# A change to a kernel

A Trainium2 kernel in Tile for eight cores. Each change is traced through the code before it is run; then its result is given, and at the end why.

## The inputs

From the reference program:

~~~python
kernel_name = 'mk_adaln_d1_jaxref_r8_571bf2'
~~~

The reference program's inputs, by name, type and shape, before any split over the cores:

~~~text
L0_attn_X: bfloat16 [4, 256, 256]
L0_attn_W_in: bfloat16 [768, 256]
L0_attn_b_in: bfloat16 [768]
L0_attn_W_out: bfloat16 [256, 256]
L0_attn_b_out: bfloat16 [256]
L0_ffn_router_w: bfloat16 [8, 256]
L0_ffn_Wg: bfloat16 [8, 704, 256]
L0_ffn_Wu: bfloat16 [8, 704, 256]
L0_ffn_Wd: bfloat16 [8, 256, 704]
L0_c: bfloat16 [4, 256]
L0_wmod: bfloat16 [256, 1536]
~~~

## The kernel

This version passes the check below. Lines that stand in the diff are not repeated here, as marked.

~~~python
# ... lines 1 to 10 stand in the diff
AX = ("core_a", "core_b")
def input_shard_spec():
    return {
        "L0_attn_X": (AX, None, None),
        "L0_c": (AX, None),
        "L0_ffn_Wg": ("hbm", None, None),
# ... lines 17 to 29 stand in the diff
    X, C = ins["L0_attn_X"], ins["L0_c"]
    W_in, b_in = ins["L0_attn_W_in"], ins["L0_attn_b_in"]
    W_out, b_out = ins["L0_attn_W_out"], ins["L0_attn_b_out"]
# ... lines 33 to 72 stand in the diff
                t = sb.tile([128, 2, 1408], BF, name=f"{nm}T{p}")
                nc.sync.dma_start(out=t[:], in_=W[2 * p:2 * p + 2].rearrange("e f d -> (e f) d"),
                                  transpose=True)
                lst.append(t)
            for q in range(2):
                e = 2 * p + q
                t = sb.tile([128, 6, 256], BF, name=f"wdT{e}")
                src = Wd[e]
# ... lines 81 to 335 stand in the diff
            for i in range(6):
                if q == 0:
# ... lines 338 to 399 stand in the diff
~~~

## The check

Each version is built for the chip and then run in the instruction-level simulator with its race detector on. The run must end, and the outputs must be finite and agree with the reference within bounds. A version can fail by a data race, a semaphore race, a deadlock, NaN or inf, wrong values, a read of memory that it has not written, or a refusal by the build. The simulator fills memory that was never written with NaN and refuses most reads of bytes that still belong to an earlier tile. Tile gives a tile its slot at its first write; tiles of one tag take their slots in the order in which the code first writes them, while other ready work may be reordered; a deadlock over slots is found when the kernel is built.

## Change 1, to the kernel above

~~~diff
--- before.py
+++ after.py
@@ -1,10 +1,9 @@
 import numpy as np
-import ml_dtypes
 import concourse.bass as bass
 from concourse import mybir
-from concourse.masks import make_identity
 from concourse.replica_groups import get_cc_xor_peer_info
 BF = mybir.dt.bfloat16
+FH = mybir.dt.float16
 F32 = mybir.dt.float32
 ACTF = mybir.ActivationFunctionType
 ALU = mybir.AluOpType
@@ -17,13 +16,14 @@
         "L0_ffn_Wu": ("hbm", None, None),
         "L0_ffn_Wd": ("hbm", None, None),
     }
-def _rope_tables():
+def _tables():
     inv = 1.0 / 10000.0 ** (np.arange(0, 128, 2, dtype=np.float64) / 128.0)
     fr = np.repeat(np.arange(256, dtype=np.float64)[:, None] * inv[None, :], 2, axis=1)
-    cos, sin = np.cos(fr), np.sin(fr)
+    sign = np.tile([-1.0, 1.0], 64)[None, :]
+    cos, sin = np.cos(fr), np.sin(fr) * sign
     tok = lambda t: t.reshape(2, 128, 128).transpose(1, 0, 2).reshape(128, 256)
-    cat = np.concatenate([tok(cos), tok(sin), cos.T, sin.T], axis=1)
-    return cat.astype(ml_dtypes.bfloat16)
+    cat = np.concatenate([np.eye(128), tok(cos), tok(sin), cos.T, sin.T], axis=1)
+    return cat.astype(np.float16)
 def kernel(tc, ins, outs):
     nc = tc.nc
     out = outs[0]
@@ -33,40 +33,43 @@
     RW, Wg, Wu, Wd, WM = (ins["L0_ffn_router_w"], ins["L0_ffn_Wg"], ins["L0_ffn_Wu"],
                           ins["L0_ffn_Wd"], ins["L0_wmod"])
     V, S, G, T = nc.vector, nc.scalar, nc.gpsimd, nc.tensor
-    tables = nc.inline_tensor(_rope_tables(), name="rope_tables")
+    tables = nc.inline_tensor(_tables(), name="const_tables")
+    ET = mybir.EngineType
     with (
         tc.sbuf_pool(name="sb", bufs=1) as sb,
         tc.sbuf_pool(name="wk", bufs=3) as wk,
         tc.psum_pool(name="ps", bufs=6) as psp,
         tc.psum_pool(name="acc", bufs=2) as accp,
+        tc.manual_schedule(engines={ET.PE, ET.Activation, ET.DVE, ET.Pool, ET.SP}),
     ):
         def ps(shape, dt=F32, name="ps"):
             return psp.tile(shape, dt, name=name, tag="ps")
+        def swap(ap):
+            return bass.AP(ap.tensor, ap.offset + 1, [*list(ap.ap)[:-1], [2, ap.shape[-1] // 2], [-1, 2]])
         x = sb.tile([128, 2, 256], BF, name="x")
         nc.sync.dma_start(out=x[:], in_=X[0].rearrange("(a p) d -> p a d", p=128))
-        cc_ = sb.tile([128, 2], BF, name="ccol")
-        with nc.allow_non_contiguous_dma(reason="256 element conditioning vector"):
-            G.dma_start(out=cc_[:], in_=C[0].rearrange("(k p) -> p k", p=128))
+        ccol = sb.tile([128, 2], BF, name="ccol")
+        bocol = sb.tile([128, 2], BF, name="bocol")
+        brow = sb.tile([1, 768], BF, name="brow")
+        rw = sb.tile([8, 256], BF, name="rw")
+        with nc.allow_non_contiguous_dma(reason="256 element vectors"):
+            G.dma_start(out=ccol[:], in_=C[0].rearrange("(k p) -> p k", p=128))
+            G.dma_start(out=brow[:], in_=b_in[:].rearrange("(o n) -> o n", o=1))
+            G.dma_start(out=bocol[:], in_=b_out[:].rearrange("(k p) -> p k", p=128))
+        tab = sb.tile([128, 1152], FH, name="tab")
+        S.dma_start(out=tab[:], in_=tables[:, :])
         wmA = sb.tile([128, 2, 768], BF, name="wmA")
         wmB = sb.tile([128, 2, 768], BF, name="wmB")
         WMr = WM.rearrange("(k p) n -> p k n", p=128)
-        nc.scalar.dma_start(out=wmA[:], in_=WMr[:, :, 0:768])
+        nc.sync.dma_start(out=wmA[:], in_=WMr[:, :, 0:768])
         winT = sb.tile([128, 2, 768], BF, name="winT")
         nc.sync.dma_start(out=winT[:], in_=W_in[:, :], transpose=True)
-        tab = sb.tile([128, 4, 256], BF, name="tab")
-        nc.scalar.dma_start(out=tab[:], in_=tables[:, :].rearrange("p (a d) -> p a d", a=4))
-        brow = sb.tile([1, 768], BF, name="brow")
-        G.dma_start(out=brow[:], in_=b_in[:].rearrange("(o n) -> o n", o=1))
-        worow = sb.tile([1, 256], BF, name="worow")
-        G.dma_start(out=worow[:], in_=b_out[:].rearrange("(o n) -> o n", o=1))
         woutT = sb.tile([128, 2, 256], BF, name="woutT")
         nc.sync.dma_start(out=woutT[:], in_=W_out[:, :], transpose=True)
-        nc.scalar.dma_start(out=wmB[:], in_=WMr[:, :, 768:1536])
-        rw = sb.tile([8, 256], BF, name="rw")
-        G.dma_start(out=rw[:], in_=RW[:, :])
-        rwo = sb.tile([4, 256], BF, name="rwo")
+        S.dma_start(out=wmB[:], in_=WMr[:, :, 768:1536])
         pid = G.partition_id()
-        G.dma_start(out=rwo[:], in_=RW[bass.ds((pid % 2) * 4, 4), :])
+        G.dma_start(out=rw[0:4], in_=RW[bass.ds((pid % 2) * 4, 4), :])
+        G.dma_start(out=rw[4:8], in_=RW[bass.ds(4 - (pid % 2) * 4, 4), :])
         wgT, wuT, wdT = [], [], []
         for p in range(2):
             for (lst, W, nm) in ((wgT, Wg, "wg"), (wuT, Wu, "wu")):
@@ -81,255 +84,189 @@
                 src = bass.AP(src.tensor, src.offset - 64 * q, [[704, 256], [1, 768]])
                 nc.sync.dma_start(out=t[:], in_=src, transpose=True)
                 wdT.append(t)
-        ident = sb.tile([128, 128], BF, name="ident")
-        identf = sb.tile([128, 128], F32, name="identf")
-        make_identity(nc, ident[:])
-        G.tensor_copy(identf[:], ident[:])
-        ones = sb.tile([128, 128], BF, name="ones")
+        ident = tab[:, 0:128]
+        ones = sb.tile([128, 128], FH, name="ones")
         V.memset(ones[:], 1.0)
-        onesr = sb.tile([1, 256], BF, name="onesr")
+        onesr = sb.tile([1, 256], FH, name="onesr")
         V.memset(onesr[:], 1.0)
-        recv = sb.tile([128, 8, 512], BF, name="recv")
         mhalf = sb.tile([128, 2], F32, name="mhalf")
         V.memset(mhalf[:], -0.5)
-        def ln_stats(src, name):
-            st = sb.tile([128, 2, 6], F32, name=name + "st")
-            mv = sb.tile([128, 2, 2], F32, name=name + "mv")
-            rs = sb.tile([128, 2], F32, name=name + "rs")
-            nm = sb.tile([128, 2], F32, name=name + "nm")
-            for a in range(2):
-                V.bn_stats(st[:, a], src[:, a])
-                V.bn_aggr(mv[:, a], st[:, a])
-                V.tensor_scalar(rs[:, a:a + 1], mv[:, a, 1:2], 1e-5, None, ALU.add)
-                G.tensor_tensor(rs[:, a:a + 1], rs[:, a:a + 1], mhalf[:, 0:1], ALU.pow)
-                V.scalar_tensor_tensor(nm[:, a:a + 1], mv[:, a, 0:1], -1.0, rs[:, a:a + 1],
-                                       ALU.mult, ALU.mult)
-            return mv, rs, nm
-        mv1, rs1, nm1 = ln_stats(x, "l1")
-        xh = sb.tile([128, 2, 256], BF, name="xh")
-        V.tensor_scalar(xh[:, 0], x[:, 0], rs1[:, 0:1], nm1[:, 0:1], ALU.mult, ALU.add)
-        S.activation(xh[:, 1], x[:, 1], ACTF.Identity, bias=nm1[:, 1:2], scale=rs1[:, 1:2])
-        xhf = sb.tile([128, 2, 256], F32, name="xhf")
-        for a in range(2):
-            G.tensor_scalar(xhf[:, a], x[:, a], rs1[:, a:a + 1], nm1[:, a:a + 1], ALU.mult, ALU.add)
+        recvs = [sb.tile([128, 8, 128], F32, name=f"recv{a}") for a in range(2)]
+        recv = [r[:].bitcast(BF) for r in recvs]
+        for a in range(2):
+            V.memset(recvs[a][:], 0.0)
+        junk_ps = accp.tile([128, 512], F32, name="junk_ps", tag="oacc")
+        def warm(n, cols=512):
+            for _ in range(n):
+                T.matmul(junk_ps[:, 0:cols], ones[:],
+                         ones[:].unsqueeze(1).to_broadcast([128, cols // 128, 128]), start=True, stop=True)
+        warm(8)
         sf = sb.tile([128, 2], F32, name="sf")
-        S.activation(sf[:], cc_[:], ACTF.Silu)
-        shi = sb.tile([128, 2], BF, name="shi")
-        V.tensor_copy(shi[:], sf[:])
-        slo = sb.tile([128, 2], BF, name="slo")
-        V.tensor_tensor(slo[:], sf[:], shi[:], ALU.subtract)
-        sB = sb.tile([128, 2, 2, 128], BF, name="sB")
-        for h, s_ in enumerate((shi, slo)):
-            for k in range(2):
-                G.tensor_copy(sB[:, h, k], s_[:, k:k + 1].to_broadcast([128, 128]))
-        mc_ps = ps([128, 4], name="mcA")
-        for j in range(4):
-            for k in range(2):
-                T.matmul(mc_ps[:, j:j + 1], wmA[:, k, j * 128:(j + 1) * 128], shi[:, k:k + 1],
-                         start=(k == 0), stop=(k == 1))
-        mc1 = sb.tile([128, 4], F32, name="mc1")
-        V.tensor_copy(mc1[:, 0:2], mc_ps[:, 0:2])
-        V.tensor_scalar(mc1[:, 2:4], mc_ps[:, 2:4], 1.0, None, ALU.add)
-        tr = ps([128, 2, 256], BF, name="tr1")
-        for k in range(2):
-            for a in range(2):
-                T.transpose(tr[:, k, a * 128:(a + 1) * 128], xh[:, a, k * 128:(k + 1) * 128], ident[:])
-        hT = sb.tile([128, 2, 256], BF, name="hT")
+        S.activation(sf[:], ccol[:], ACTF.Silu)
+        shl = sb.tile([128, 2, 2], FH, name="shl")
+        S.copy(shl[:, :, 0], sf[:])
+        st1 = sb.tile([128, 2, 6], F32, name="st1")
+        mv1 = sb.tile([128, 2, 2], F32, name="mv1")
+        rs1 = sb.tile([128, 2], F32, name="rs1")
+        for a in range(2):
+            V.bn_stats(st1[:, a], x[:, a])
+        for a in range(2):
+            V.bn_aggr(mv1[:, a], st1[:, a])
+        V.tensor_scalar(rs1[:], mv1[:, :, 1], 1e-5, None, ALU.add)
+        G.tensor_tensor(rs1[:], rs1[:], mhalf[:], ALU.pow)
+        V.tensor_tensor(shl[:, :, 1], sf[:], shl[:, :, 0], ALU.subtract)
+        def mod_cols(w, name):
+            p_ = ps([128, 6], name=name)
+            for j in range(6):
+                for k in range(2):
+                    for h in range(2):
+                        T.matmul(p_[:, j:j + 1], w[:, k, j * 128:(j + 1) * 128], shl[:, k, h:h + 1],
+                                 start=(j + k + h == 0), stop=(j == 5 and k + h == 2))
+            return p_
+        def clamp(src, name):
+            mag = sb.tile([128, 2], F32, name=name + "mag")
+            sg = sb.tile([128, 2], F32, name=name + "sg")
+            V.tensor_scalar(mag[:], src, 0.25, None, ALU.max)
+            V.tensor_scalar(sg[:], src, -1.0, 0.25, ALU.mult, ALU.max)
+            V.tensor_tensor(mag[:], mag[:], sg[:], ALU.max)
+            V.tensor_scalar(sg[:], src, 0.0, 2.0, ALU.is_ge, ALU.mult)
+            V.scalar_tensor_tensor(mag[:], sg[:], -1.0, mag[:], ALU.add, ALU.mult)
+            return mag
+        mcA_ps = mod_cols(wmA, "mcA")
+        xh = sb.tile([128, 2, 256], FH, name="xh")
+        mc1 = sb.tile([128, 6], F32, name="mc1")
+        S.copy(mc1[:], mcA_ps[:])
+        for a in range(2):
+            V.tensor_scalar(xh[:, a], x[:, a], mv1[:, a, 0:1], rs1[:, a:a + 1], ALU.subtract, ALU.mult)
+        V.tensor_scalar(mc1[:, 2:4], mc1[:, 2:4], 1.0, None, ALU.add)
+        kvs = [ps([128, 512], name=f"kv{a}") for a in range(2)]
+        q1_ps = ps([128, 2, 256], name="q1")
+        q2_ps = ps([128, 256], name="q2")
+        for a in range(2):
+            T.matmul(kvs[a][:], onesr[:, 0:128], brow[:, 256:768], start=True, stop=False)
+        T.matmul(q1_ps[:, 0], brow[:, 0:128], onesr[:], start=True, stop=False)
+        T.matmul(q1_ps[:, 1], swap(brow[:, 0:128]), onesr[:], start=False, stop=False)
+        T.matmul(q2_ps[:], brow[:, 128:256], onesr[:], start=True, stop=False)
+        tr = ps([128, 2, 256], FH, name="tr1")
+        for a in range(2):
+            for k in range(2):
+                T.transpose(tr[:, k, a * 128:(a + 1) * 128], xh[:, a, k * 128:(k + 1) * 128], ident)
+        hT = sb.tile([128, 2, 256], FH, name="hT")
         V.tensor_scalar(hT[:, 0], tr[:, 0], mc1[:, 2:3], mc1[:, 0:1], ALU.mult, ALU.add)
         S.activation(hT[:, 1], tr[:, 1], ACTF.Identity, bias=mc1[:, 1:2], scale=mc1[:, 3:4])
-        wrT = sb.tile([128, 2, 2, 64, 2], BF, name="wrT")
-        brr = sb.tile([1, 2, 64, 2], BF, name="brr")
-        for i, off in enumerate((0, 256)):
-            src = winT[:, :, off:off + 128].rearrange("p k (i two) -> p k i two", two=2)
-            G.tensor_scalar(wrT[:, i, :, :, 0], src[:, :, :, 1], -1.0, None, ALU.mult)
-            G.tensor_copy(wrT[:, i, :, :, 1], src[:, :, :, 0])
-            srb = brow[:, off:off + 128].rearrange("p (i two) -> p i two", two=2)
-            G.tensor_scalar(brr[:, i, :, 0], srb[:, :, 1], -1.0, None, ALU.mult)
-            G.tensor_copy(brr[:, i, :, 1], srb[:, :, 0])
-        wrT_ = wrT[:].rearrange("p q k i two -> p q k (i two)")
-        brr_ = brr[:].rearrange("p q i two -> p q (i two)")
-        kv0 = ps([128, 512], name="kv0")
-        kv1 = ps([128, 512], name="kv1")
-        kvs = (kv0, kv1)
-        kr_ps = ps([128, 2, 128], name="kr")
-        for a in range(2):
-            T.matmul(kvs[a][:], onesr[:, 0:128], brow[:, 256:768], start=True, stop=False)
-            T.matmul(kr_ps[:, a], onesr[:, 0:128], brr_[:, 1], start=(a == 0), stop=False)
         for a in range(2):
             for k in range(2):
                 T.matmul(kvs[a][:], hT[:, k, a * 128:(a + 1) * 128], winT[:, k, 256:768],
                          start=False, stop=(k == 1))
-            for k in range(2):
-                T.matmul(kr_ps[:, a], hT[:, k, a * 128:(a + 1) * 128], wrT_[:, 1, k],
-                         start=False, stop=(k == 1 and a == 1))
-        q1_ps = ps([128, 2, 256], name="q1")
-        q2_ps = ps([128, 256], name="q2")
-        T.matmul(q1_ps[:, 0], brow[:, 0:128], onesr[:], start=True, stop=False)
-        T.matmul(q1_ps[:, 1], brr_[:, 0], onesr[:], start=False, stop=False)
-        T.matmul(q2_ps[:], brow[:, 128:256], onesr[:], start=True, stop=False)
         for k in range(2):
             T.matmul(q1_ps[:, 0], winT[:, k, 0:128], hT[:, k], start=False, stop=False)
-            T.matmul(q1_ps[:, 1], wrT_[:, 0, k], hT[:, k], start=False, stop=(k == 1))
+            T.matmul(q1_ps[:, 1], swap(winT[:, k, 0:128]), hT[:, k], start=False, stop=(k == 1))
+        for k in range(2):
             T.matmul(q2_ps[:], winT[:, k, 128:256], hT[:, k], start=False, stop=(k == 1))
+        ga = clamp(mc1[:, 4:6], "ga")
+        gabo = sb.tile([128, 2], F32, name="gabo")
+        V.tensor_tensor(gabo[:], ga[:], bocol[:], ALU.mult)
+        dg = sb.tile([128, 2, 128], FH, name="dg")
+        dgb = sb.tile([128, 2, 128], FH, name="dgb")
+        for k in range(2):
+            V.tensor_scalar(dg[:, k], ident, ga[:, k:k + 1], None, ALU.mult)
+        for k in range(2):
+            S.activation(dgb[:, k], ident, ACTF.Copy, scale=gabo[:, k:k + 1])
+        gr_ps = ps([128, 256], name="gr_ps")
+        T.matmul(gr_ps[:], ones[:], dg[:].rearrange("p k d -> p (k d)"), start=True, stop=True)
+        mcB_ps = mod_cols(wmB, "mcB")
+        x2_ps = ps([128, 2, 256], name="x2")
+        T.matmul(x2_ps[:], ident, x[:], start=True, stop=False)
+        for a in range(2):
+            T.matmul(x2_ps[:, a], ones[:], dgb[:].rearrange("p k d -> p (k d)"), start=False, stop=False)
+            for k in range(2):
+                T.matmul(x2_ps[:, a, k * 128:(k + 1) * 128], hT[:, k, a * 128:(a + 1) * 128], dg[:, k],
+                         start=False, stop=False)
         n2 = sb.tile([128, 2], F32, name="n2")
-        junk = sb.tile([128, 2, 256], BF, name="junk")
-        prod = sb.tile([128, 2, 256], BF, name="prod")
-        t1 = sb.tile([128, 2, 128], BF, name="t1")
-        t2 = sb.tile([128, 2, 128], BF, name="t2")
-        rn = sb.tile([128, 2], BF, name="rn")
-        cosK = tab[:, 0].rearrange("p (a d) -> p a d", a=2)
-        sinK = tab[:, 1].rearrange("p (a d) -> p a d", a=2)
+        junk = sb.tile([128, 2, 256], FH, name="junk")
+        prod = sb.tile([128, 2, 256], FH, name="prod")
+        t1 = sb.tile([128, 2, 128], FH, name="t1")
+        t2 = sb.tile([128, 2, 128], FH, name="t2")
+        vt = sb.tile([128, 2, 256], FH, name="vt")
+        cosK = tab[:, 128:384].rearrange("p (a d) -> p a d", a=2)
+        sinK = tab[:, 384:640].rearrange("p (a i two) -> p a i two", a=2, two=2)
+        grow = sb.tile([128, 256], FH, name="grow")
+        S.copy(grow[:], gr_ps[:])
         for a in range(2):
             S.activation(junk[:, a], kvs[a][:, 0:256], ACTF.Square, accum_out=n2[:, a:a + 1])
         for a in range(2):
+            S.copy(vt[:, a], kvs[a][:, 256:512])
+        for a in range(2):
             V.tensor_tensor(t1[:, a], kvs[a][:, 0:128], cosK[:, a], ALU.mult)
-            V.tensor_tensor(t2[:, a], kr_ps[:, a], sinK[:, a], ALU.mult)
-            V.tensor_tensor(t1[:, a], t1[:, a], t2[:, a], ALU.add)
-            V.tensor_tensor(prod[:, a, 0:128], t1[:, a], kvs[a][:, 256:384], ALU.mult)
-            vt = wk.tile([128, 128], BF, name="vt")
-            S.copy(vt[:], kvs[a][:, 384:512])
-            V.tensor_tensor(prod[:, a, 128:256], kvs[a][:, 128:256], vt[:], ALU.mult)
+            V.tensor_tensor(t2[:, a].rearrange("p (i two) -> p i two", two=2), swap(kvs[a][:, 0:128]),
+                            sinK[:, a], ALU.mult)
         rnf = sb.tile([128, 2], F32, name="rnf")
         V.tensor_scalar(rnf[:], n2[:], 1e-24, None, ALU.max)
-        G.tensor_tensor(rn[:], rnf[:], mhalf[:], ALU.pow)
+        G.tensor_tensor(rnf[:], rnf[:], mhalf[:], ALU.pow)
+        V.tensor_tensor(t1[:], t1[:], t2[:], ALU.add)
+        for a in range(2):
+            V.tensor_tensor(prod[:, a, 128:256], kvs[a][:, 128:256], vt[:, a, 128:256], ALU.mult)
+        V.tensor_tensor(prod[:, :, 0:128], t1[:], vt[:, :, 0:128], ALU.mult)
+        rn = sb.tile([128, 2, 2], BF, name="rn")
+        V.tensor_copy(rn[:, 0], rnf[:])
+        V.tensor_tensor(rn[:, 1], rnf[:], rn[:, 0], ALU.subtract)
         A_ps = ps([128, 2], name="A")
-        for d in range(2):
-            for a in range(2):
-                T.matmul(A_ps[:, d:d + 1], prod[:, a, d * 128:(d + 1) * 128], rn[:, a:a + 1],
-                         start=(a == 0), stop=(a == 1))
+        for d in (1, 0):
+            for h in range(2):
+                for a in range(2):
+                    T.matmul(A_ps[:, d:d + 1], prod[:, a, d * 128:(d + 1) * 128], rn[:, h, a:a + 1],
+                             start=(d == 1 and h + a == 0), stop=(d == 0 and h + a == 2))
+        wog = sb.tile([128, 2, 256], FH, name="wog")
+        V.tensor_tensor(wog[:], woutT[:], grow[:].unsqueeze(1).to_broadcast([128, 2, 256]), ALU.mult)
+        qT = sb.tile([128, 2, 256], FH, name="qT")
+        qs = sb.tile([128, 2, 256], FH, name="qs")
+        S.copy(qs[:], q1_ps[:])
+        S.copy(qT[:, 1], q2_ps[:])
+        V.tensor_tensor(qs[:], qs[:], tab[:, 640:1152].rearrange("p (a d) -> p a d", a=2), ALU.mult)
         A_sb = sb.tile([128, 2], F32, name="A_sb")
         V.tensor_copy(A_sb[:], A_ps[:])
-        qT = sb.tile([128, 2, 256], BF, name="qT")
-        u1 = sb.tile([128, 256], BF, name="u1")
-        u2 = sb.tile([128, 256], BF, name="u2")
-        S.copy(qT[:, 1], q2_ps[:])
-        V.tensor_tensor(u1[:], q1_ps[:, 0], tab[:, 2], ALU.mult)
-        V.tensor_tensor(u2[:], q1_ps[:, 1], tab[:, 3], ALU.mult)
-        V.tensor_tensor(qT[:, 0], u1[:], u2[:], ALU.add)
-        r1_ps = ps([128, 512], name="r1")
-        T.matmul(r1_ps[:, 0:256], onesr[:, 0:128], worow[:], start=True, stop=False)
-        T.matmul(r1_ps[:, 256:512], onesr[:, 0:128], onesr[:], start=False, stop=False)
-        for k in range(2):
-            T.matmul(r1_ps[:], sB[:, 0, k], wmA[:, k, 0:512], start=False, stop=(k == 1))
-        ga_ps = ps([128, 256], name="ga_ps")
-        for k in range(2):
-            for h in range(2):
-                T.matmul(ga_ps[:], sB[:, h, k], wmA[:, k, 512:768],
-                         start=(k == 0 and h == 0), stop=(k == 1 and h == 1))
-        r1 = sb.tile([128, 2, 256], F32, name="r1s")
-        S.copy(r1[:], r1_ps[:].rearrange("p (a d) -> p a d", a=2))
-        def clamp(src, name):
-            mag = sb.tile([128, 256], F32, name=name + "mag")
-            S.activation(mag[:], src, ACTF.Abs)
-            sg = sb.tile([128, 256], F32, name=name + "sg")
-            V.tensor_scalar(sg[:], src, 0.0, 2.0, ALU.is_ge, ALU.mult)
-            G.tensor_scalar(sg[:], sg[:], -1.0, None, ALU.add)
-            G.tensor_scalar(mag[:], mag[:], 0.25, None, ALU.max)
-            G.tensor_tensor(mag[:], mag[:], sg[:], ALU.mult)
-            return mag
-        ga = clamp(ga_ps[:], "ga")
-        xr = sb.tile([128, 2, 256], F32, name="xr")
-        bc2 = lambda t: t.unsqueeze(1).to_broadcast([128, 2, 256])
-        G.tensor_tensor(r1[:], r1[:], bc2(ga[:]), ALU.mult)
-        wog = sb.tile([128, 2, 256], BF, name="wog")
-        G.tensor_tensor(wog[:], woutT[:], bc2(ga[:]), ALU.mult)
-        G.tensor_tensor(xhf[:], xhf[:], bc2(r1[:, 1]), ALU.mult)
-        G.tensor_tensor(xr[:], x[:], bc2(r1[:, 0]), ALU.add)
-        G.tensor_tensor(xr[:], xr[:], xhf[:], ALU.add)
-        x2_ps = ps([128, 2, 256], name="x2")
-        wa = sb.tile([128, 2, 256], BF, name="wa")
+        wa = sb.tile([128, 2, 256], FH, name="wa")
+        S.activation(wa[:, 1], wog[:, 1], ACTF.Copy, scale=A_sb[:, 1:2])
         V.tensor_scalar(wa[:, 0], wog[:, 0], A_sb[:, 0:1], None, ALU.mult)
-        S.activation(wa[:, 1], wog[:, 1], ACTF.Copy, scale=A_sb[:, 1:2])
-        T.matmul(x2_ps[:], identf[:], xr[:], start=True, stop=False)
-        for a in range(2):
-            for k in range(2):
+        V.tensor_tensor(qT[:, 0], qs[:, 0], qs[:, 1], ALU.add)
+        warm(2)
+        for a in range(2):
+            for k in (1, 0):
                 T.matmul(x2_ps[:, a], qT[:, k, a * 128:(a + 1) * 128], wa[:, k],
-                         start=False, stop=(k == 1 and a == 1))
-        mv2, rs2, nm2 = ln_stats(x2_ps, "l2")
-        xhi = sb.tile([128, 2, 256], BF, name="xhi")
-        xf = sb.tile([128, 2, 256], F32, name="xf")
-        V.tensor_scalar(xhi[:, 0], x2_ps[:, 0], rs2[:, 0:1], nm2[:, 0:1], ALU.mult, ALU.add)
+                         start=False, stop=(k == 0 and a == 1))
+        mc2 = sb.tile([128, 6], F32, name="mc2")
+        S.copy(mc2[:], mcB_ps[:])
+        rT_ps = ps([128, 2, 8], name="rT")
+        for k in range(2):
+            T.matmul(rT_ps[:, k], rw[:, k * 128:(k + 1) * 128], tab[0:8, 0:8], start=(k == 0), stop=(k == 1))
+        rT = sb.tile([128, 2, 8], BF, name="rT_s")
+        S.copy(rT[:], rT_ps[:])
+        st2 = sb.tile([128, 2, 6], F32, name="st2")
+        mv2 = sb.tile([128, 2, 2], F32, name="mv2")
+        rs2 = sb.tile([128, 2], F32, name="rs2")
+        nm2 = sb.tile([128, 2], F32, name="nm2")
+        for a in range(2):
+            V.bn_stats(st2[:, a], x2_ps[:, a])
+        for a in range(2):
+            V.bn_aggr(mv2[:, a], st2[:, a])
+        V.tensor_scalar(rs2[:], mv2[:, :, 1], 1e-5, None, ALU.add)
+        G.tensor_tensor(rs2[:], rs2[:], mhalf[:], ALU.pow)
+        V.tensor_scalar(mc2[:, 2:4], mc2[:, 2:4], 1.0, None, ALU.add)
+        gb = clamp(mc2[:, 4:6], "gb")
+        rgb = sb.tile([128, 2], F32, name="rgb")
+        V.reciprocal(rgb[:], gb[:])
+        V.scalar_tensor_tensor(nm2[:], mv2[:, :, 0], -1.0, rs2[:], ALU.mult, ALU.mult)
+        xhi = sb.tile([128, 2, 256], FH, name="xhi")
         S.activation(xhi[:, 1], x2_ps[:, 1], ACTF.Identity, bias=nm2[:, 1:2], scale=rs2[:, 1:2])
-        for a in range(2):
-            S.activation(xf[:, a], x2_ps[:, a], ACTF.Identity, bias=nm2[:, a:a + 1], scale=rs2[:, a:a + 1])
-        x2h = sb.tile([128, 2, 256], F32, name="x2h")
-        S.activation(x2h[:], x2_ps[:], ACTF.Copy, scale=0.5)
-        mcB_ps = ps([128, 4], name="mcB")
-        for j in range(4):
-            for k in range(2):
-                T.matmul(mcB_ps[:, j:j + 1], wmB[:, k, j * 128:(j + 1) * 128], shi[:, k:k + 1],
-                         start=(k == 0), stop=(k == 1))
-        mc2 = sb.tile([128, 4], F32, name="mc2")
-        V.tensor_copy(mc2[:, 0:2], mcB_ps[:, 0:2])
-        V.tensor_scalar(mc2[:, 2:4], mcB_ps[:, 2:4], 1.0, None, ALU.add)
-        tr2 = ps([128, 2, 256], BF, name="tr2")
-        for k in range(2):
-            for a in range(2):
-                T.transpose(tr2[:, k, a * 128:(a + 1) * 128], xhi[:, a, k * 128:(k + 1) * 128], ident[:])
-        h2T = sb.tile([128, 2, 256], BF, name="h2T")
+        V.tensor_scalar(xhi[:, 0], x2_ps[:, 0], mv2[:, 0, 0:1], rs2[:, 0:1], ALU.subtract, ALU.mult)
+        tr2 = ps([128, 2, 256], FH, name="tr2")
+        warm(4)
+        for a in range(2):
+            for k in range(2):
+                T.transpose(tr2[:, k, a * 128:(a + 1) * 128], xhi[:, a, k * 128:(k + 1) * 128], ident)
+        h2T = sb.tile([128, 2, 256], FH, name="h2T")
         V.tensor_scalar(h2T[:, 0], tr2[:, 0], mc2[:, 2:3], mc2[:, 0:1], ALU.mult, ALU.add)
         S.activation(h2T[:, 1], tr2[:, 1], ACTF.Identity, bias=mc2[:, 1:2], scale=mc2[:, 3:4])
-        hiT = sb.tile([128, 2, 256], BF, name="hiT")
-        S.copy(hiT[:], tr2[:])
-        rT_ps = ps([128, 2, 16], BF, name="rT")
-        for k in range(2):
-            T.transpose(rT_ps[:, k, 0:8], rw[:, k * 128:(k + 1) * 128], ident[0:8, 0:8])
-            T.transpose(rT_ps[:, k, 8:12], rwo[:, k * 128:(k + 1) * 128], ident[0:4, 0:4])
-        rT = sb.tile([128, 2, 12], BF, name="rT_s")
-        V.tensor_copy(rT[:], rT_ps[:, :, 0:12])
-        rf = sb.tile([128, 2, 12], F32, name="rf")
-        rhl = sb.tile([128, 2, 24], BF, name="rhl")
-        for k in range(2):
-            V.tensor_scalar(rf[:, k], rT[:, k], mc2[:, 2 + k:3 + k], None, ALU.mult)
-        V.tensor_copy(rhl[:, :, 0:12], rf[:])
-        V.tensor_tensor(rhl[:, :, 12:24], rf[:], rhl[:, :, 0:12], ALU.subtract)
-        sbB = sb.tile([128, 2, 128], BF, name="sbB")
-        G.tensor_copy(sbB[:], mc2[:, 0:2].unsqueeze(2).to_broadcast([128, 2, 128]))
-        xlo = sb.tile([128, 2, 256], BF, name="xlo")
-        G.tensor_tensor(xlo[:], xf[:], xhi[:], ALU.subtract)
-        tr3 = ps([128, 2, 256], BF, name="tr3")
-        for k in range(2):
-            for a in range(2):
-                T.transpose(tr3[:, k, a * 128:(a + 1) * 128], xlo[:, a, k * 128:(k + 1) * 128], ident[:])
-        loT = sb.tile([128, 2, 256], BF, name="loT")
-        S.copy(loT[:], tr3[:])
-        lg_ps = ps([128, 2, 24], name="lg")
-        for a in range(2):
-            sl = slice(a * 128, (a + 1) * 128)
-            for k in range(2):
-                T.matmul(lg_ps[:, a, :], hiT[:, k, sl], rhl[:, k, :], start=(k == 0), stop=False)
-            for k in range(2):
-                T.matmul(lg_ps[:, a, 0:12], loT[:, k, sl], rhl[:, k, 0:12], start=False, stop=False)
-            for k in range(2):
-                T.matmul(lg_ps[:, a, 0:12], sbB[:, k], rT[:, k], start=False, stop=(k == 1))
-        lg1 = sb.tile([128, 2, 12], F32, name="lg1")
-        lg = sb.tile([128, 2, 12], F32, name="lg_s")
-        V.tensor_copy(lg1[:], lg_ps[:, :, 12:24])
-        V.tensor_tensor(lg[:], lg_ps[:, :, 0:12], lg1[:], ALU.add)
-        top = sb.tile([128, 2, 8], F32, name="top")
-        mid = sb.tile([128, 2], F32, name="mid")
-        th = sb.tile([128, 2, 4], F32, name="th")
-        sel = sb.tile([128, 2, 4], F32, name="sel")
-        comb = sb.tile([128, 2, 4], F32, name="comb")
-        for a in range(2):
-            V.max(top[:, a], lg[:, a, 0:8])
-        V.tensor_tensor(mid[:], top[:, :, 0], top[:, :, 1], ALU.add)
-        V.tensor_scalar(mid[:], mid[:], -0.5, None, ALU.mult)
-        for a in range(2):
-            S.activation(th[:, a], lg[:, a, 8:12], ACTF.Tanh, bias=mid[:, a:a + 1])
-            V.tensor_scalar(sel[:, a], lg[:, a, 8:12], top[:, a, 1:2], 0.5, ALU.is_ge, ALU.mult)
-        V.scalar_tensor_tensor(comb[:], th[:], 1.0, sel[:], ALU.add, ALU.mult)
-        gb_ps = ps([128, 256], name="gb_ps")
-        for k in range(2):
-            for h in range(2):
-                T.matmul(gb_ps[:], sB[:, h, k], wmB[:, k, 512:768],
-                         start=(k == 0 and h == 0), stop=(k == 1 and h == 1))
-        gb = clamp(gb_ps[:], "gb")
-        rgb = sb.tile([128, 256], F32, name="rgb")
-        V.reciprocal(rgb[:], gb[:])
-        acc = sb.tile([128, 2, 256], F32, name="acc")
-        G.tensor_tensor(acc[:], x2h[:], bc2(rgb[:]), ALU.mult)
-        G.memset(recv[:], 0.0)
         segs = {}
         for e in range(4):
             base, q = 11 * (e // 2), e % 2
@@ -338,62 +275,112 @@
                     segs.setdefault(base + i, []).append((e, i, slice(0, 128) if i < 5 else slice(0, 64)))
                 else:
                     segs.setdefault(base + 5 + i, []).append((e, i, slice(0, 128) if i else slice(64, 128)))
-        oacc = {}
-        started, left = set(), {e: 6 for e in range(4)}
-        y = sb.tile([128, 2, 256], BF, name="y")
+        oacc, started = {}, set()
+        left = {(e, a): 6 for e in range(4) for a in range(2)}
+        acc = sb.tile([128, 2, 256], F32, name="acc")
+        comb = sb.tile([128, 2, 4], F32, name="comb")
         acts = {}
         def gate_up(g):
-            gp = ps([128, 2, 256], name="gp")
-            up = ps([128, 2, 256], name="up")
+            tiles, toks = g
+            w_ = (toks.stop - toks.start)
+            n = len(tiles)
+            gp = ps([128, 512], name="gp")
+            up = ps([128, 512], name="up")
             for (dst, w) in ((gp, wgT), (up, wuT)):
-                for i in range(2):
-                    j = 2 * g + i
+                for i, j in enumerate(tiles):
                     t, jj = w[j // 11], j % 11
                     for k in range(2):
-                        T.matmul(dst[:, i], t[:, k, jj * 128:(jj + 1) * 128], h2T[:, k],
+                        T.matmul(dst[:, i * w_:(i + 1) * w_], t[:, k, jj * 128:(jj + 1) * 128], h2T[:, k, toks],
                                  start=(k == 0), stop=(k == 1))
-            sg = wk.tile([128, 2, 256], BF, name="sg")
-            S.activation(sg[:], gp[:], ACTF.Silu)
-            at = wk.tile([128, 2, 256], BF, name="at")
-            V.tensor_tensor(at[:], sg[:], up[:], ALU.mult)
+            sg = wk.tile([128, 512], BF, name="sg")
+            S.activation(sg[:, 0:n * w_], gp[:, 0:n * w_], ACTF.Silu)
+            at = wk.tile([128, 512], BF, name="at")
+            V.tensor_tensor(at[:, 0:n * w_], sg[:, 0:n * w_], up[:, 0:n * w_], ALU.mult)
             acts[g] = at
         def down(g):
+            tiles, toks = g
+            w_ = (toks.stop - toks.start)
             at = acts.pop(g)
-            for i in range(2):
-                j = 2 * g + i
+            for i, j in enumerate(tiles):
                 for (e, idx, rows) in segs[j]:
-                    if e not in oacc:
-                        oacc[e] = accp.tile([128, 2, 256], F32, name="oacc", tag="oacc")
-                    left[e] -= 1
-                    for a in range(2):
-                        T.matmul(oacc[e][:, a], at[rows, i, a * 128:(a + 1) * 128], wdT[e][rows, idx, :],
-                                 start=(e not in started), stop=(left[e] == 0 and a == 1))
-                        started.add(e)
-                    if left[e] == 0:
-                        for a in range(2):
-                            V.scalar_tensor_tensor(acc[:, a], oacc[e][:, a], comb[:, a, e:e + 1], acc[:, a],
-                                                   ALU.mult, ALU.add)
-        for g in range(11):
+                    key = e if e < 2 else 2 + toks.start // 128
+                    for a in range(toks.start // 128, toks.stop // 128):
+                        okey = (e, -1) if e < 2 else (e, a)
+                        if okey not in oacc:
+                            oacc[okey] = accp.tile([128, 512], F32, name="oacc", tag="oacc")
+                        left[e, a] -= 1
+                        o_ = oacc[okey][:, a * 256:(a + 1) * 256]
+                        c0 = i * w_ + a * 128 - toks.start
+                        T.matmul(o_, at[rows, c0:c0 + 128], wdT[e][rows, idx, :],
+                                 start=(okey not in started), stop=(left[e, a] == 0 and (e > 1 or a == 1)))
+                        started.add(okey)
+                        if left[e, a] == 0 and (e > 1 or a == 1):
+                            for a_ in ((a,) if e > 1 else (0, 1)):
+                                V.scalar_tensor_tensor(acc[:, a_], oacc[okey][:, a_ * 256:(a_ + 1) * 256],
+                                                       comb[:, a_, e:e + 1], acc[:, a_], ALU.mult, ALU.add)
+        both = slice(0, 256)
+        groups = [((2 * g, 2 * g + 1), both) for g in range(5)] + [((10,), both)]
+        for a in range(2):
+            sl = slice(a * 128, (a + 1) * 128)
+            groups += [((11, 12, 13, 14), sl), ((15, 16, 17, 18), sl), ((19, 20, 21), sl)]
+        gate_up(groups[0])
+        lg_ps = ps([128, 2, 8], name="lg")
+        for a in range(2):
+            for k in range(2):
+                T.matmul(lg_ps[:, a, :], h2T[:, k, a * 128:(a + 1) * 128], rT[:, k, :],
+                         start=(a + k == 0), stop=(a + k == 2))
+        dgB = sb.tile([128, 2, 2, 128], FH, name="dgB")
+        for h, s_ in enumerate((gb, rgb)):
+            for k in range(2):
+                V.tensor_scalar(dgB[:, h, k], ident, s_[:, k:k + 1], None, ALU.mult)
+        gbr_ps = ps([128, 512], name="gbr")
+        T.matmul(gbr_ps[:], ones[:], dgB[:].rearrange("p h k d -> p (h k d)"), start=True, stop=True)
+        gbr = sb.tile([128, 2, 256], F32, name="gbr_s")
+        S.copy(gbr[:], gbr_ps[:].rearrange("p (h d) -> p h d", h=2))
+        lg = sb.tile([128, 2, 8], F32, name="lg_s")
+        top = sb.tile([128, 2, 8], F32, name="top")
+        mid = sb.tile([128, 2], F32, name="mid")
+        th = sb.tile([128, 2, 4], F32, name="th")
+        sel = sb.tile([128, 2, 4], F32, name="sel")
+        V.tensor_copy(lg[:], lg_ps[:])
+        for a in range(2):
+            V.max(top[:, a], lg[:, a, 0:8])
+        V.tensor_tensor(mid[:], top[:, :, 0], top[:, :, 1], ALU.add)
+        V.tensor_scalar(mid[:], mid[:], -0.5, None, ALU.mult)
+        for a in range(2):
+            S.activation(th[:, a], lg[:, a, 0:4], ACTF.Tanh, bias=mid[:, a:a + 1])
+            V.tensor_scalar(sel[:, a], lg[:, a, 0:4], top[:, a, 1:2], 0.5, ALU.is_ge, ALU.mult)
+        V.scalar_tensor_tensor(comb[:], th[:], 1.0, sel[:], ALU.add, ALU.mult)
+        for a in range(2):
+            V.scalar_tensor_tensor(acc[:, a], x2_ps[:, a], 0.5, gbr[:, 1], ALU.mult, ALU.mult)
+        y = [sb.tile([128, 256], BF, name=f"y{a}") for a in range(2)]
+        o = sb.tile([128, 2, 4, 256], BF, name="o")
+        def gather(a):
+            V.tensor_tensor(y[a][:], acc[:, a], gbr[:, 0], ALU.mult)
+            with tc.collective(replica_groups=[list(range(8))], shared_outs=[recvs[a][:]], sems=1) as cc:
+                (s_,) = cc.sems
+                for arm in tc.SwitchCoreId([ET.Pool], n=128):
+                    r = arm.logical % 8
+                    info = get_cc_xor_peer_info(arm.logical, r)
+                    cc.remote_dma(recv[a][:, r], y[a][:], remote_sem=s_,
+                                  pid=info.peer_pid, routing_id=info.peer_routing_id,
+                                  dma_engine_mask=info.peer_dma_mask)
+                    if r == 0:
+                        total = sum(bin(get_cc_xor_peer_info(arm.logical + q, q).peer_dma_mask).count("1")
+                                    for q in range(8))
+                        cc.wait_inc(s_, total, acquire=[recvs[a][:]])
+        def finish(a):
+            for h in range(2):
+                rr = recv[a][:, 4 * h:4 * h + 4].rearrange("p (b two) d -> p b two d", two=2)
+                V.tensor_add(o[:, a, 2 * h:2 * h + 2], rr[:, :, 0], rr[:, :, 1])
+                nc.sync.dma_start(out=out[2 * h:2 * h + 2, a * 128:(a + 1) * 128, :].rearrange("b p d -> p b d"),
+                                  in_=o[:, a, 2 * h:2 * h + 2])
+        for i, g in enumerate(groups[1:]):
             gate_up(g)
-            if g:
-                down(g - 1)
-        down(10)
-        for a in range(2):
-            V.tensor_tensor(y[:, a], acc[:, a], gb[:], ALU.mult)
-        with tc.collective(replica_groups=[list(range(8))], shared_outs=[recv[:]], sems=1) as cc:
-            (s_,) = cc.sems
-            for arm in tc.SwitchCoreId([mybir.EngineType.Pool], n=128):
-                r = arm.logical % 8
-                info = get_cc_xor_peer_info(arm.logical, r)
-                cc.remote_dma(recv[:, r], y[:].rearrange("p a d -> p (a d)"), remote_sem=s_,
-                              pid=info.peer_pid, routing_id=info.peer_routing_id,
-                              dma_engine_mask=info.peer_dma_mask)
-                if r == 0:
-                    total = sum(bin(get_cc_xor_peer_info(arm.logical + q, q).peer_dma_mask).count("1")
-                                for q in range(8))
-                    cc.wait_inc(s_, total, acquire=[recv[:]])
-        o = sb.tile([128, 4, 512], BF, name="o")
-        for b in range(4):
-            V.tensor_add(o[:, b], recv[:, 2 * b], recv[:, 2 * b + 1])
-            nc.sync.dma_start(out=out[b].rearrange("(a p) d -> p a d", p=128),
-                              in_=o[:, b].rearrange("p (a d) -> p a d", a=2))
+            down(groups[i])
+            if i == 8:
+                gather(0)
+        down(groups[-1])
+        gather(1)
+        finish(0)
+        finish(1)
~~~

### Trace

1. Hunks in order.
 - Imports: `ml_dtypes` and `make_identity` go, `FH` is added. `_tables` is 128 + 4·256 = 1152 fp16 columns, with an identity in front and a sign folded into sin.
 - Setup: `tc.manual_schedule` over five engines, a `swap` access pattern, DMAs moved between queues, `rw` filled by two DMAs.
 - Constants: `ident` is now a slice of `tab`; `recvs` are two F32 tiles viewed as BF; `junk_ps` takes a slot of tag `oacc`.
 - Norm 1, modulation, QKV, `x2_ps`, norm 2 and router are rewritten in fp16. Tag `ps` has 6 slots.
 - MLP: `groups` of (tiles, token slice); the last two experts are split by token half. The gather is split in two.

2. Table columns. Identity 0:128, cos 128:384, signed sin 384:640, cos.T and sin.T 640:1152. `cosK`, `sinK` and the `qs` multiply use exactly these. Rope on an even column needs −k[odd]·sin, and on an odd one +k[even]·sin; `sign` is [-1, 1] and `swap` exchanges the neighbours. The formula holds.

3. Does `swap` leave its slice? The offset is +1, with steps [2, 64] and [-1, 2]. The lowest element is +1−1 = 0 and the highest is 1+126 = 127. It stays inside, and dim 0 still carries the partitions. As a stationary operand it has two free dims, 128 elements in all. The Trainium skill does not say that this is illegal for a weight load; some build risk stays.

4. New names and first reads. `ones`, `onesr`, `mhalf` and `recvs` get memsets. `bocol`, `brow`, `ccol` and `tab` get DMAs. `rw[0:4]` takes this core's four router rows and `rw[4:8]` the rows at `4 - (pid % 2) * 4`, so either parity fills all 8. The `rT_ps` matmuls contract over those 8 partitions with `tab[0:8, 0:8]`, an identity. Nothing is read unwritten.

5. PSUM flags in `mod_cols`. `start` is true only at j=k=h=0. That clears the bank's bits, so each later column's first matmul overwrites and its next three add; this is the Trainium skill's PSUM page on the zero region. `A_ps` starts at d=1 and d=0 then overwrites on clear bits. `rT_ps` and `lg_ps` follow the same form. `x2_ps` starts with the N=512 identity matmul and all later ones add. Values close.

6. Algebra of x2. The former sum was x + ga·(shift + b_out) + ga·(1+scale)·xhat + attention. Now identity·x, `ones`·diag(ga·b_out), hT·diag(ga) and qT·wa are added, and hT already contains shift and 1+scale. Equal. `clamp` gives max(src, −src, 0.25) times 2·(src≥0)−1, also equal.

7. Can tag `ps` deadlock now that PE order is fixed? `mcA`, `kv0`, `kv1`, `q1`, `q2`, `tr1` fill 6 slots. `gr_ps` takes `mcA`'s after `S.copy(mc1[:], mcA_ps[:])`. `mcB` takes `tr1`'s after both `hT` writes. `x2` needs a further slot: `S.copy(grow[:], gr_ps[:])` waits only on PE work already issued, so that frees one. `A` needs `prod`, by which time the kv tiles are being released; their readers wait on neither A nor x2. No cycle there.

8. The long-lived tile is `x2_ps`, released only after `acc`, which needs `gbr`, which follows `lg` on PE. Counting live tiles: x2, gp, up, lg, gbr are 5 of 6. Strict rotation would put `lg` on x2's slot (x2 is the ninth tile, `lg` the fifteenth) and lock up. Tile, however, hands out slots from a pool of free ones, and those of `A`, `rT`, `mcB` and `tr2` are free or become free without `lg`. Closed by the free pool.

9. Tag `oacc`, 2 slots: `junk_ps`, then (0,-1). (1,-1) waits for the last `warm(4)`, earlier on PE. (2,0) first writes at j=11, after expert 0's sums were read at j=5; (3,0) waits for expert 1's, read at j=10. (2,1) at group 9 waits for (2,0), ended at j=16 in group 7. (3,1) at j=16 of group 10 waits for (3,0), ended in group 8. `comb` and `acc` are issued on Vector before any of those reads.

10. Loops of `down`. For (0,1) with 256 tokens, i=1, a=1: c0 = 256+128 = 384, fine. The middle trip (10,) uses columns 0:256 only, all written. For the last trip (19,20,21) with tokens 128:256, i=2: c0 = 256+128−128 = 256, and w_=128 agrees. `left` is 6 per (e, a) and `segs` gives 6 pieces per expert. For e<2, the start at a=0 clears the bank and a=1 overwrites.

11. `acts[g] = at` keys a dict with a tuple holding a slice. Python accepts that only from 3.12 on. The interpreter version is not shown, so this remains a risk, not a finding.

12. Gather timing. `gather(0)` follows `down(groups[8])`; experts 0 and 1 ended by group 5, and 2 and 3 for a=0 by group 8, so `acc[:, 0]` is final. Each collective has its own `recvs[a]`, `y[a]` and semaphore. Only the r=0 core waits, as its slots alone receive. Pool on core 0 waits on peers whose sends do not need its second collective, so no cycle. `finish` pairs slots 2b and 2b+1 into `out[b]`.

13. Operands. Each Vector instruction has one PSUM input at most: `t1` kv with table, `acc` x2 with `gbr`. Pool touches only SBUF. PSUM fp16 writes are PE transposes with contiguous even runs. Matmuls mix fp16 with bf16, neither being F32; the Trainium skill does not forbid it.

14. Router precision: the hi/lo split is gone, and fp16 `h2T` keeps about 11 bits against bf16 `rT`. A near tie could flip an expert for a token. Much of the remaining path is now fp16 where it was bf16, so overall error should fall. fp16 `junk` overflows only for |k| above 256, which is unlikely.

15. Weighing: no certain fault. Left are build acceptance (slice key, 3-D weight pattern, mixed dtypes) and a router flip. The riskiest new access is the long hold of `x2_ps` past `lg`, closed by five live tiles against `bufs=6`. A pass is the forecast.

Verdict before the run: it passes the check (chance of passing: 71 in 100).

### Result

The version was refused by the build.

~~~text
AssertionError: matmul: the stationary operand (lhsT) lowers to [[768, 1], [2, 64], [-1, 2]], which must be a [K, M] pattern with exactly one free dimension (got 3 dims including the partition dim); slice or rearrange lhsT so its free dims merge (the compiler back end: "RHS AP can only have one free dimension")
~~~

## Trying a fix

Step 3 found the place and left it as build risk. The printed `[[768, 1], [2, 64], [-1, 2]]` is `swap(brow[:, 0:128])`: row 768, one partition, two free dims that cannot merge. `swap(winT[:, k, 0:128])` makes the same slip. Both need swapped columns stored contiguously; the Vector reads through `swap` are not lhsT.

~~~diff
--- before.py
+++ after.py
@@ -143,8 +143,17 @@
         q1_ps = ps([128, 2, 256], name="q1")
         q2_ps = ps([128, 256], name="q2")
+        bsw = sb.tile([1, 64, 2], BF, name="bsw")
+        wsw = sb.tile([128, 2, 64, 2], BF, name="wsw")
+        bsrc = brow[:, 0:128].rearrange("p (i two) -> p i two", two=2)
+        wsrc = winT[:, :, 0:128].rearrange("p k (i two) -> p k i two", two=2)
+        for i in range(2):
+            G.tensor_copy(bsw[:, :, i], bsrc[:, :, 1 - i])
+            G.tensor_copy(wsw[:, :, :, i], wsrc[:, :, :, 1 - i])
+        bsw_ = bsw[:].rearrange("p i two -> p (i two)")
+        wsw_ = wsw[:].rearrange("p k i two -> p k (i two)")
         for a in range(2):
             T.matmul(kvs[a][:], onesr[:, 0:128], brow[:, 256:768], start=True, stop=False)
         T.matmul(q1_ps[:, 0], brow[:, 0:128], onesr[:], start=True, stop=False)
-        T.matmul(q1_ps[:, 1], swap(brow[:, 0:128]), onesr[:], start=False, stop=False)
+        T.matmul(q1_ps[:, 1], bsw_, onesr[:], start=False, stop=False)
         T.matmul(q2_ps[:], brow[:, 128:256], onesr[:], start=True, stop=False)
         tr = ps([128, 2, 256], FH, name="tr1")
@@ -161,5 +170,5 @@
         for k in range(2):
             T.matmul(q1_ps[:, 0], winT[:, k, 0:128], hT[:, k], start=False, stop=False)
-            T.matmul(q1_ps[:, 1], swap(winT[:, k, 0:128]), hT[:, k], start=False, stop=(k == 1))
+            T.matmul(q1_ps[:, 1], wsw_[:, k], hT[:, k], start=False, stop=(k == 1))
         for k in range(2):
             T.matmul(q2_ps[:], winT[:, k, 128:256], hT[:, k], start=False, stop=(k == 1))
~~~

Each of the two weight operands now has one free dim of 128 unit steps, with the neighbours exchanged and the sign still in the table. The Pool copies read only loaded SBUF, wait on nothing from PE, and add 516 bytes a partition before padding. No PSUM slot is added. What weighs more is code the build has not reached: the negative step on Vector, the slice in a dictionary key, the two collectives under `manual_schedule`, and router precision. Chance of passing: 66 in 100.

The patched version failed with a semaphore race.

~~~text
concourse.bass_interp.WorkerRaceCondition: Worker process crashed during simulation: 2 (exit code 1), 7 (exit code 1), 8 (exit code 1)
Worker 2 raised bass_rust.SemaphoreRace: Pool (I-648) waits for semaphore $255 monotonic_255 >= 16, which can be met by core 1 (I-639) (incremented it to 2), core 6 (I-639) (incremented it to 4), core 4 (I-639) (incremented it to 6), core 3 (I-639) (incremented it to 8), core 2 (I-639) (incremented it to 10), core 7 (I-639) (incremented it to 12), core 5 (I-639) (incremented it to 14), core 0 (I-639) (incremented it to 16) and also by core 6 (I-639) (incremented it to 4), core 4 (I-639) (incremented it to 6), core 3 (I-639) (incremented it to 8), core 2 (I-639) (incremented it to 10), core 7 ( [cut]
(The other workers' errors are in this exception's `raised`, and on stderr.)
~~~

### A second try, on top of the first

The first fault is gone: the weight operands build and the simulation runs. What shows now was hidden behind it. Worker 2's Pool (I-648) waits for `monotonic_255` to reach 16, met by I-639 of all eight cores at 2 each. Data goes only to the core with r=0, so these are likely the ready signals of a collective. The list of the other way to reach 16 is cut; likely it holds a signal of the second collective. `gather` now opens a collective twice, where one stood before. Nothing is received on seven cores, so a fast core's second signal is ordered neither after a slow peer's first wait nor after the increments that it counts. One ready exchange is needed: one collective carries both halves, each with its own buffer and count. A delay on one core would order nothing on its peers.

~~~diff
--- before.py
+++ after.py
@@ -367,16 +367,20 @@
         def gather(a):
             V.tensor_tensor(y[a][:], acc[:, a], gbr[:, 0], ALU.mult)
-            with tc.collective(replica_groups=[list(range(8))], shared_outs=[recvs[a][:]], sems=1) as cc:
-                (s_,) = cc.sems
+        def send():
+            with tc.collective(replica_groups=[list(range(8))],
+                               shared_outs=[recvs[0][:], recvs[1][:]], sems=2) as cc:
+                s0, s1 = cc.sems
                 for arm in tc.SwitchCoreId([ET.Pool], n=128):
                     r = arm.logical % 8
                     info = get_cc_xor_peer_info(arm.logical, r)
-                    cc.remote_dma(recv[a][:, r], y[a][:], remote_sem=s_,
-                                  pid=info.peer_pid, routing_id=info.peer_routing_id,
-                                  dma_engine_mask=info.peer_dma_mask)
+                    for a, s_ in enumerate((s0, s1)):
+                        cc.remote_dma(recv[a][:, r], y[a][:], remote_sem=s_,
+                                      pid=info.peer_pid, routing_id=info.peer_routing_id,
+                                      dma_engine_mask=info.peer_dma_mask)
                     if r == 0:
                         total = sum(bin(get_cc_xor_peer_info(arm.logical + q, q).peer_dma_mask).count("1")
                                     for q in range(8))
-                        cc.wait_inc(s_, total, acquire=[recvs[a][:]])
+                        for a, s_ in enumerate((s0, s1)):
+                            cc.wait_inc(s_, total, acquire=[recvs[a][:]])
         def finish(a):
             for h in range(2):
@@ -392,4 +396,5 @@
         down(groups[-1])
         gather(1)
+        send()
         finish(0)
         finish(1)
~~~

No second collective is left to signal early, and the passing kernel also had just one. Both halves keep their own transfer, buffer and semaphore, so `finish(0)` depends only on the first count; only the early start of the first transfer is given up. Each semaphore still gains `total` from eight sends. The new risks are two buffers in `shared_outs` and `sems=2`. Values, router flips above all, have not been compared yet. Chance of passing: 77 in 100.

The patched version passed the check.

The run confirms in the simulator, not on a chip, that the patched version is free of the race and keeps its values within bounds. The patch cures the fault and gives up the early first transfer; both halves now leave after `gather(1)`. "One ready exchange is needed" is too strong: ordering the second signals after the peers' waits would serve too. The first try's "516 bytes" should be 768, 256 for `bsw` and 512 for `wsw`. That the signals are ready signals, and what fills the cut list, were guesses.

## Why change 1 failed

The rule that decides the build comes from the message: outside DoubleRow, a matmul's stationary operand must lower to exactly one free dimension, once the free dims that can merge have merged. The swapped offsets run 1, 0, 3, 2, so no single step describes them. Before the change the interleaved copies `wrT` and `brr` were flattened with `(i two)` and kept to the rule.

The race has another rule. For a wait for at least a count, an increment that it did not count is safe when ordered after the wait, or after the increments that it counted. The printed message does not show which increments complete the other way to 16; if they are signals of the second collective, the merge into one collective removes them, and the passing run agrees with that. Disjoint buffers `recvs[0]` and `recvs[1]` do not order one round's signals against the other's.

On a chip. The build refuses this version, so no program exists and nothing reaches a chip.

The trace in hindsight. Step 3 reached the deciding operand. It wrote "As a stationary operand it has two free dims, 128 elements in all" and left it as a build risk. The printed code gave a hint: before the change, `wrT` and `brr` were interleaved copies, flattened before the matmul. Writing out 1, 0, 3, 2 shows that the swapped view cannot be flattened so.

Step 13 checked operands by engine, memory and dtype, but not the free dimensions of a stationary operand. Step 15 named the "3-D weight pattern" and then ranked the hold of `x2_ps` above it.

Step 12 says "Only the r=0 core waits". That is so of the data count alone: in the first try's run, Pool on worker 2 waits at I-648 for increments from all eight cores. The step also says that "Pool on core 0 waits on peers" for the data. `cc.wait_inc` by default executes nothing itself; the later reads of `recvs[a]` in `finish` are among what waits for that count. The step looked for a cycle between the two collectives and gave each its own semaphore, but did not ask whether signals of the second could satisfy a wait of the first.

To carry over. When a change replaces a materialised copy by a reordered view as a matmul's stationary operand, write out its [step, count] list and check that the free dimensions merge into one. When it splits one collective into two, also check what orders the second one's signals after every peer's wait in the first, or after the increments that this wait counts.
